# A change to a kernel

A Trainium2 kernel in raw Bass. Each change is traced through the code before it is run; then its result is given, and at the end why.

## The inputs

From the reference program:

~~~python
kernel_name = 'mk_seq_postln_d1_jaxref_r8_d5901f'
_drawn_inputs = setup_inputs
def setup_inputs(seed: int=0):
    np.random.seed(seed)
    _w = jnp.asarray
    def _L0_attn_setup():
        import jax, jax.numpy as jnp
        import numpy as np
        import math
        B, T, C = (2, 256, 256)
        NH, L = (16, 128)
        key = jax.random.key(seed)
        ks = jax.random.split(key, 7)
        s = 0.02
        return {'x': jax.random.normal(ks[0], (B, T, C), dtype=jnp.float32), 'W_lat': jax.random.normal(ks[1], (C, L), dtype=jnp.float32) * s, 'b_lat': jnp.zeros((L,), dtype=jnp.float32), 'W_d': jax.random.normal(ks[2], (C, NH * L), dtype=jnp.float32) * s, 'b_d': jnp.zeros((NH * L,), dtype=jnp.float32), 'W_proj': jax.random.normal(ks[3], (NH * L, C), dtype=jnp.float32) * s, 'b_proj': jnp.zeros((C,), dtype=jnp.float32)}
    _L0_attn_in = _L0_attn_setup()
    def _L0_ffn_setup():
        import jax, jax.numpy as jnp
        import numpy as np
        B, S, D, DFF = (4, 512, 256, 1024)
        CAPACITY_FACTOR = 0.5
        K = int(CAPACITY_FACTOR * S)
        key = jax.random.key(seed)
        ks = jax.random.split(key, 5)
        hidden_states = jax.random.normal(ks[0], (B, S, D), dtype=jnp.float32)
        router_weight = jax.random.normal(ks[1], (D,), dtype=jnp.float32) * 0.02
        router_bias = jnp.zeros((1,), dtype=jnp.float32)
        w1 = jax.random.normal(ks[2], (D, DFF), dtype=jnp.float32) * (1.0 / np.sqrt(D))
        b1 = jnp.zeros((DFF,), dtype=jnp.float32)
        w2 = jax.random.normal(ks[3], (DFF, D), dtype=jnp.float32) * (1.0 / np.sqrt(DFF))
        b2 = jnp.zeros((D,), dtype=jnp.float32)
        return {'hidden_states': hidden_states, 'router_weight': router_weight, 'router_bias': router_bias, 'w1': w1, 'b1': b1, 'w2': w2, 'b2': b2}
    _L0_ffn_in = _L0_ffn_setup()
    _d = {'L0_attn_x': _L0_attn_in['x'], 'L0_attn_W_lat': _L0_attn_in['W_lat'], 'L0_attn_b_lat': _L0_attn_in['b_lat'], 'L0_attn_W_d': _L0_attn_in['W_d'], 'L0_attn_b_d': _L0_attn_in['b_d'], 'L0_attn_W_proj': _L0_attn_in['W_proj'], 'L0_attn_b_proj': _L0_attn_in['b_proj'], 'L0_ffn_router_weight': _L0_ffn_in['router_weight'], 'L0_ffn_router_bias': _L0_ffn_in['router_bias'], 'L0_ffn_w1': _L0_ffn_in['w1'], 'L0_ffn_b1': _L0_ffn_in['b1'], 'L0_ffn_w2': _L0_ffn_in['w2'], 'L0_ffn_b2': _L0_ffn_in['b2']}
    _x0 = _d['L0_attn_x']
    _d['L0_attn_x'] = jax.random.normal(jax.random.fold_in(jax.random.key(seed), 1), (2, 512, 256), dtype=_x0.dtype)
    del _x0
    return _d
def setup_inputs(seed=0):
    import zlib
    import numpy as np
    out = dict(_drawn_inputs(seed))
    spreads = {'L0_attn_b_lat': (0.0, 0.1),
     'L0_attn_b_d': (0.0, 2.0),
     'L0_attn_b_proj': (0.0, 0.1),
     'L0_ffn_b1': (0.0, 0.596),
     'L0_ffn_b2': (0.0, 0.411)}
    factors = {'L0_attn_W_d': 6.639}
    for name, (base, spread) in spreads.items():
        noise = np.random.default_rng([zlib.crc32(name.encode()), seed]).standard_normal(out[name].shape)
        drawn = base * np.exp(spread * noise) if base else spread * noise
        out[name] = jnp.asarray(drawn.astype(out[name].dtype))
    for name, factor in factors.items():
        out[name] = (out[name] * factor).astype(out[name].dtype)
    return out
~~~

## The kernel

This version passes the check below. Parts that the changes do not touch are left out, as marked.

~~~python
import math
from contextlib import ExitStack
import concourse.bass as bass
from concourse import mybir
F32 = mybir.dt.float32
F32R = mybir.dt.float32r
U32 = mybir.dt.uint32
BF16 = mybir.dt.bfloat16
ACT = mybir.ActivationFunctionType
ALU = mybir.AluOpType
P = 128
BATCH, SEQ, DIM = 2, 512, 256
HEADS, LAT = 16, 128
# ... lines 14 to 19 left out
UNITS = BATCH * HEADS
# ... lines 21 to 27 left out
def mk_layer_kernel(nc, x, W_lat, b_lat, W_d, b_d, W_proj, b_proj, router_w, router_b,
                    w1, b1, w2, b2, out):
    with ExitStack() as top:
# ... lines 31 to 53 left out
        B_LAT, B_ONE, BIASES = HEADS, HEADS + 1, HEADS + 1 + FCH
        bias_rows = sb("bias_rows", [BIASES, P])
        bias_cols = sb("bias_cols", [P, BIASES])
# ... lines 57 to 90 left out
        bank = [top.enter_context(nc.psum_tensor(f"bank{i}", [P, 512], F32)) for i in range(6)]
        ps_s3, ps_s2, ps_s10, ps_t0, ps_t1, ps_y = bank
        ps_q, ps_q_first = ps_s3, ps_y
# ... lines 94 to 111 left out
        q_ready, q_first_done, q_hi_done, q_lo_done = (
            sem(n) for n in ("q_ready", "q_first_done", "q_hi_done", "q_lo_done"))
        mask_done = sem("mask_done")
        scores_ready, negmax_done, exp_done, rinv_done = (
            sem(n) for n in ("scores_ready", "negmax_done", "exp_done", "rinv_done"))
        norm_act, norm_dve = sem("norm_act"), sem("norm_dve")
        pt_ready, pt_last_done, pt_hi_done, pt_lo_done = (
            sem(n) for n in ("pt_ready", "pt_last_done", "pt_hi_done", "pt_lo_done"))
# ... lines 120 to 157 left out
        kT_words = [sb(f"kT_words{b}", [P, SEQ], F32R, att) for b in range(BATCH)]
        kT_hi = [sb(f"kT_hi{b}", [P, SEQ], F32R, att) for b in range(BATCH)]
        kT_lo = [sb(f"kT_lo{b}", [P, SEQ], F32R, att) for b in range(BATCH)]
        k_hi = [sb(f"k_hi{b}", [P, TILES - 1, LAT], F32R, att) for b in range(BATCH)]
        k_lo = [sb(f"k_lo{b}", [P, TILES - 1, LAT], F32R, att) for b in range(BATCH)]
        k_last = [sb(f"k_last{b}", [P, LAT], F32, att) for b in range(BATCH)]
        wd_raw = [sb(f"wd_raw{s}", [P, CH, LAT], F32, att) for s in range(2)]
        wd_hi = [sb(f"wd_hi{s}", [P, CH, LAT], F32R, att) for s in range(2)]
        wd_lo = [sb(f"wd_lo{s}", [P, CH, LAT], F32R, att) for s in range(2)]
        wp_raw = [sb(f"wp_raw{s}", [P, DIM], F32, att) for s in range(2)]
        wp_hi = [sb(f"wp_hi{s}", [P, DIM], F32R, att) for s in range(2)]
        wp_lo = [sb(f"wp_lo{s}", [P, DIM], F32R, att) for s in range(2)]
        qT_first = [sb(f"qT_first{s}", [P, P], F32, att) for s in range(2)]
        qT_hi = [sb(f"qT_hi{s}", [P, SEQ], F32R, att) for s in range(2)]
        qT_lo = [sb(f"qT_lo{s}", [P, SEQ], F32R, att) for s in range(2)]
        yT_hi, yT_lo = sb("yT_hi", [P, SEQ], F32R, att), sb("yT_lo", [P, SEQ], F32R, att)
        last_yT_hi, last_yT_lo = sb("last_yT_hi", [P, SEQ], F32R, att), sb("last_yT_lo", [P, SEQ], F32R, att)
        words = ExitStack()
        probs = [sb(f"probs{s}", [P, P_COLS], F32, words) for s in range(2)]
        words.close()
        prob_words = [sb(f"prob_words{s}", [P, P_COLS], F32R, att) for s in range(2)]
        pT_last = sb("pT_last", [P, P], F32, att)
        pT_hi, pT_lo = sb("pT_hi", [P, PT_COLS], F32R, att), sb("pT_lo", [P, PT_COLS], F32R, att)
        att.close()
        xs_hi = sb("xs_hi", [P, BATCH, CH, KEEP], F32R)
        xs_lo = sb("xs_lo", [P, BATCH, CH, KEEP], F32R)
        hid = sb("hid", [P, FCH, KEEP])
        gelu_first = sb("gelu_first", [P, 1])
        hid_hi = sb("hid_hi", [P, BATCH, FCH, KEEP], F32R)
        hid_lo = sb("hid_lo", [P, BATCH, FCH, KEEP], F32R)
        def p_tile(s, j):
            return probs[s][:, P_OFF[j]:P_OFF[j] + (j + 1) * P]
        score_bank = {3: ps_s3[:, :], 2: ps_s2[:, 0:3 * P], 1: ps_s10[:, 2 * P:4 * P], 0: ps_s10[:, 0:P]}
        turns = [([0], ps_t0, ps_t0[:, :], slice(PT_OFF[0], PT_OFF[0] + 4 * P)),
                 ([1], ps_t1, ps_t1[:, 0:3 * P], slice(PT_OFF[1], PT_OFF[1] + 3 * P)),
                 ([3, 2], ps_t0, ps_t0[:, P:3 * P], slice(PT_OFF[2], PT_OFF[2] + 2 * P))]
        def yT_of(at):
            return (last_yT_hi, last_yT_lo) if at.fixed == UNITS + 1 else (yT_hi, yT_lo)
        class Period:
            def __init__(self, p, fixed, turn):
                self.p, self.fixed, self.turn = p, fixed, turn
            def live(self, k):
                return 0 <= self.fixed + k < UNITS
            def batch(self, k):
                return (self.fixed + k) // HEADS
            def place(self, k):
                return (self.fixed + k) % 2
            def use(self, k):
                return self.turn + (self.fixed + k) // 2
            def head(self, k):
                return self.p + (k - self.batch(k) * HEADS)
        LOOPS = [(3, 5)]
        LAST = UNITS + 2
        def periods(eng, body):
            p = -1
            for first, times in LOOPS + [(LAST, 0)]:
                for q in range(p, first):
                    body(Period(q, q, 0))
                if times:
                    with eng.Fori(0, times) as i:
                        for q in range(first, first + 2):
                            body(Period(i * 2 + q, q, i))
                p = first + 2 * times
        WAKING, AWAKE = 6, 2
        CONSTS = 7
        AT_OUT = HEADS + 1
# ... lines 224 to 229 stand in the diff
            return x1[:, b * TILES:(b + 1) * TILES, :]
        hidden_banks = [[ps_s10[:, 0:KEEP], ps_s2[:, 0:KEEP], ps_s3[:, 0:KEEP]],
                        [ps_out[:, 0, :], ps_out[:, 2, :], ps_s2[:, 0:KEEP], ps_s3[:, 0:KEEP]]]
        def hidden_bank(b, f):
            return hidden_banks[b][f % len(hidden_banks[b])]
        def net_bank(b, r):
            return ((ps_y, ps_s10), (ps_t0, ps_t1))[b][r][:, 0:DIM]
        def chosen_bank(c):
            return (ps_s3, ps_s2)[c][:, 0:KEEP]
        def picked_words(b, r, a, n):
            return picked[:, b, r, a:a + n].bitcast(F32)
        def gate(b, r):
            return picked_words(b, r, GATE, 1)
        ps_kT = ps_out[:, 0:2, :].rearrange("p a d -> p (a d)")
        ps_ks = (ps_out[:, 2:4, :].rearrange("p a d -> p (a d)"), ps_y[:, :])
        block = top.enter_context(nc.Block())
        @block.sync
        def _(sp):
            wd = W_d.rearrange("(c p) n -> p c n", p=P)
            def load_wd(unit, place, head):
                wait(sp, wd_split, unit - 1)
                sp.dma_start(wd_raw[place][:], wd[:, :, bass.ds(head * LAT, LAT)]).then_inc(wd_in[place], 16)
            def load_wp(unit, place, head):
                wait(sp, wp_split, unit - 1)
                sp.dma_start(wp_raw[place][:], W_proj[bass.ds(head * LAT, LAT), :]).then_inc(wp_in[place], 16)
            def load_x(b):
                for j in range(0, TILES, 2):
                    sp.dma_start(x_nat[:, b * TILES + j:b * TILES + j + 2, :],
                                 x[b, j * P:(j + 2) * P].rearrange("(j p) d -> p j d", p=P)).then_inc(x_in[b][j // 2], 16)
            load_x(0)
            sp.dma_start(wlat_raw[:], W_lat.rearrange("(c p) l -> p c l", p=P)).then_inc(wlat_in, 16)
            load_wd(0, 0, 0)
            sp.dma_start(bias_rows[0:HEADS, :], b_d.rearrange("(h l) -> h l", l=LAT)).then_inc(bias_in, 16)
            sp.dma_start(bias_rows[B_LAT:B_LAT + 1, :], b_lat.rearrange("(a l) -> a l", a=1)).then_inc(bias_in, 16)
            sp.dma_start(bias_rows[B_ONE:B_ONE + FCH, :], b1.rearrange("(f l) -> f l", l=P)).then_inc(bias_in, 16)
            load_wd(1, 1, 1)
            load_x(1)
            load_wp(0, 0, 0)
            for dst, src in ((bproj_all, b_proj), (b2_all, b2), (rw_all, router_w), (rb_all, router_b)):
                n = src.shape[0]
                sp.dma_start(dst[:], src.rearrange("(a n) -> a n", a=1).broadcast_to([P, n])).then_inc(rows_in, 16)
            def load_picked(b):
                sp.wait_ge(pushed[b], 16 * TILES)
                sp.dma_start(picked[:, b].bitcast(F32), ranked[b][0:KEEP, :].rearrange("(r p) d -> p r d", p=P)
                             ).then_inc(picked_in[b], 16)
            def period(at):
                if at.live(3) and at.fixed >= -1:
                    load_wd(at.p + 3, at.place(3), at.head(3))
                if at.live(0) and at.fixed >= 1:
                    load_wp(at.p, at.place(0), at.head(0))
                if at.fixed == AT_REST_2:
                    load_picked(0)
                if at.fixed == 1:
                    sp.dma_start(wf_raw[:, 0:W2_AT].rearrange("p (c f) -> p c f", c=CH),
                                 w1.rearrange("(c p) f -> p c f", p=P)).then_inc(w1_in, 16)
                    sp.dma_start(wf_raw[:, W2_AT:].rearrange("p (f d) -> p f d", f=FCH),
                                 w2.rearrange("(f p) d -> p f d", p=P)).then_inc(w2_in, 16)
            def store_all(b):
                for half in range(2):
                    t = slice(b * TILES + 2 * half, b * TILES + 2 * half + 2)
                    sp.wait_ge(ln_done[b], TILES + 2 * half + 2)
                    sp.dma_start(out[b, 2 * half * P:(2 * half + 2) * P].rearrange("(j p) d -> p j d", p=P),
                                 z_all[:, t, :]).then_inc(stored[b], 16)
            periods(sp, period)
            store_all(0)
            load_picked(1)
# ... lines 296 to 300 left out
        def _(pe):
# ... lines 302 to 306 left out
            def turn_x(b):
                for half in range(2):
                    pe.wait_ge(x_in[b][half], 16)
                    for c in range(CH):
                        dst = (ps_t0, ps_t1)[c]
# ... lines 312 to 343 left out
            def turn_k(b):
                pe.wait_ge(kT_done, b + 1)
                if b:
                    pe.wait_ge(y_lo_done, AT_K - 1)
# ... lines 348 to 365 left out
            last.then_inc(q_ready, 1)
# ... lines 367 to 384 left out
            def scores(at, js):
                p, b, s = at.p, at.batch(0), at.place(0)
# ... lines 387 to 392 left out
                for j in js:
# ... lines 394 to 402 left out
                    else:
                        wait(pe, q_first_done, p + 1)
                        last = pe.matmul(dst, qT_first[s][:, :], kT[b][:, 0:P], start=True, stop=True)
                    if j != 1:
                        last.then_inc(scores_ready, 1)
            def turn(at, n):
                p, s = at.p, at.place(-1)
# ... lines 410 to 424 left out
            def queries(at):
                b, s = at.batch(1), at.place(1)
                wait(pe, wd_split, at.p + 2)
                if at.fixed == 0:
                    pe.wait_ge(q_lo_done, 1)
                    pe.wait_ge(q_first_done, 1)
                else:
                    wait(pe, negmax_done, at.p * 4 + 1)
                dst = ps_q_first if at.fixed == 0 else ps_q
# ... lines 434 to 436 left out
                last.then_inc(q_ready, 1)
            def project(at):
                b, s = at.batch(-2), at.place(-2)
                y_hi, y_lo = yT_of(at)
                head = at.fixed - 2 - b * HEADS
                wait(pe, wp_split, at.p - 1)
                wait(pe, y_lo_done, at.p - 1)
                if head == 0:
# ... lines 445 to 447 left out
                for j in range(TILES):
                    t = slice(j * P, (j + 1) * P)
                    if b and head == 0 and j % 2 == 0:
                        pe.wait_ge(x_seeded, j // 2 + 1)
                    last = product(ps_out[:, j, :], (y_hi[:, t], y_lo[:, t]), (wp_hi[s][:, :], wp_lo[s][:, :]),
                                   b == 0 and head == 0 and j % 2 == 0, head == HEADS - 1, True)
# ... lines 454 to 456 left out
            def values(at):
# ... lines 458 to 464 left out
                if at.fixed == AT_K:
# ... lines 466 to 472 left out
                wait(pe, pt_last_done, p)
                pe.matmul(ps_y[:, SEQ - P:], k_last[b][:, :], pT_last[:, :], start=False, stop=True).then_inc(y_ready, 1)
# ... lines 475 to 509 left out
            def hidden(b, fs):
                for f in fs:
                    if f == 0:
# ... lines 513 to 515 left out
                        else:
                            pe.wait_ge(wf_split, len(WF_PERIODS))
                            pe.wait_ge(negmax_done, 4 * UNITS)
# ... lines 519 to 527 left out
            def net_out(b, r, fs=range(FCH)):
                for f in fs:
                    if f == 0:
# ... lines 531 to 534 left out
                        else:
                            pe.wait_ge(y_lo_done, UNITS)
                    if r == 0:
                        pe.wait_ge(hid_split[b], f + 1)
                    w = slice(W2_AT + f * DIM, W2_AT + (f + 1) * DIM)
                    t = slice(r * P, (r + 1) * P)
                    last = product(net_bank(b, r), (hid_hi[:, b, f, t], hid_lo[:, b, f, t]),
                                   (wf_hi[:, w], wf_lo[:, w]), f == 0, f == FCH - 1)
                    if f == FCH - 1:
                        last.then_inc(net_ready[b], 1)
            def period(at):
                if at.fixed == 0:
                    first_scores()
                elif at.live(0):
                    scores(at, (3, 2))
                if at.fixed == UNITS:
                    hidden(0, range(0, 1))
                if at.live(-1):
                    turn(at, 0)
                    turn(at, 1)
                if at.fixed == AT_K:
                    turn_k(1)
                if at.fixed == AT_PICKED:
                    turn_picked()
                if at.live(0):
                    scores(at, (1, 0))
                if at.fixed == 0:
                    turn_k(0)
                if at.live(1) and at.fixed >= 0:
                    queries(at)
                if at.live(1):
                    if at.live(-1):
                        turn(at, 2)
                    if at.fixed == 0:
                        project_k_second()
                    if at.live(-2):
                        project(at)
                elif at.live(0):
                    project(at)
                    turn(at, 2)
                elif at.live(-1):
                    hidden(0, range(1, 3))
                    turn(at, 2)
                if at.live(-1):
                    values(at)
                if at.fixed in (UNITS, UNITS + 1):
                    project(at)
                if at.fixed in (AT_TURN, AT_RANK):
                    pe.wait_ge(pt_lo_done, at.p * 3 - 1)
                if at.fixed == AT_TURN:
                    turn_scores(0, ps_t1)
                if at.fixed == AT_RANK:
                    rank_cols(0, ps_t1)
            periods(pe, period)
            hidden(0, range(3, FCH))
            net_out(0, 0, range(0, 2))
            turn_scores(1, ps_t0)
            net_out(0, 0, range(2, FCH))
            rank_cols(1, ps_t1)
            net_out(0, 1, range(0, 4))
            gather(0)
            net_out(0, 1, range(4, 5))
            gather(1)
            net_out(0, 1, range(5, FCH))
            hidden(1, range(FCH))
            for r in range(RCH):
                net_out(1, r)
        @block.scalar
        def _(act):
            def split_queries(k, place, head, period):
# ... lines 605 to 611 stand in the diff
                act.activation(qT_hi[place][:, P:], src[:, P:], ACT.Identity, bias=bias,
                               scale=1.0).then_inc(q_hi_done, 1)
            def x_high(b):
                for c in range(CH):
                    act.wait_ge(x_turned, CH * b + c + 1)
                    act.copy(xT_hi[b][:, c, :], (ps_t0, ps_t1)[c][:, :]).then_inc(x_hi_done, 1)
            def kT_high(b):
                if b:
                    act.wait_ge(kT_done, 2)
                    act.copy(kT_hi[1][:, :], kT[1][:, :]).then_inc(kT_hi_done, 1)
                else:
                    act.wait_ge(kT_ready, 1)
                    act.activation(kT_hi[0][:, :], ps_kT, ACT.Identity, bias=bias_cols[:, B_LAT:B_LAT + 1],
                                   scale=1.0).then_inc(kT_hi_done, 1)
            def kT_bias(b):
                if b:
                    act.wait_ge(kT_ready, 2)
                else:
                    act.wait_ge(kT_split, 1)
                act.activation(kT[b][:, :], ps_kT, ACT.Identity, bias=bias_cols[:, B_LAT:B_LAT + 1],
                               scale=1.0).then_inc(kT_done, 1)
            def k_high(b):
                act.wait_ge(k_turned, b + 1)
                act.copy(k_last[b][:, :], ps_ks[b][:, SEQ - P:]).then_inc(k_last_done, 1)
                act.copy(k_hi[b][:, :, :], ps_ks[b][:, 0:SEQ - P].rearrange("p (j l) -> p j l", l=LAT)).then_inc(k_hi_done, 1)
            x_high(0)
            act.wait_ge(wd_in[0], 16)
            act.copy(wd_hi[0][:], wd_raw[0][:]).then_inc(wd_hi_done, 1)
            act.wait_ge(bias_done, 1)
            kT_high(0)
            split_queries(0, 0, 0, -1)
            kT_bias(0)
            x_high(1)
            def exps(at, js):
                s = at.place(0)
                for j in js:
                    wait(act, negmax_done, at.p * 4 + 4 - j)
                    act.activation(p_tile(s, j), p_tile(s, j), ACT.Exp, bias=negmax[:, s, j:j + 1],
                                   scale=-1.0, accum_out=sums[:, s, j:j + 1]).then_inc(exp_done, 1)
            def turned(at, n):
                wait(act, pt_ready, at.p * 3 - 2 + n)
                if n == 2 and at.fixed != UNITS:
                    act.copy(pT_last[:, :], ps_t0[:, 0:P]).then_inc(pt_last_done, 1)
                act.copy(pT_hi[:, turns[n][3]], turns[n][2]).then_inc(pt_hi_done, 1)
            def period(at):
                p = at.p
                if at.live(-2):
                    wait(act, y_ready, p - 1)
                    if at.fixed != UNITS + 1:
                        wait(act, proj_done, p - 2)
                    act.copy(yT_of(at)[0][:, :], ps_y[:, :]).then_inc(y_hi_done, 1)
                if at.fixed - 1 == AT_TURN:
                    row_of_scores(0, ps_t1)
                if at.fixed == AT_STATS:
                    seed(0)
                if at.live(-1):
                    wait(act, y_ready, p - 1)
                    turned(at, 0)
                    turned(at, 1)
                if at.fixed == AT_K:
                    k_high(1)
                if at.fixed == AT_PICKED:
                    act.wait_ge(gathered[0], 1)
                    act.mul(xs_hi[:, 0, :, :].rearrange("p c k -> p (c k)"), ps_y[:, :], 0.5).then_inc(xs_hi_done[0], 1)
                if at.fixed == UNITS:
                    act.wait_ge(consts, CONSTS)
# ... lines 678 to 683 stand in the diff
                    exps(at, (2,))
                if at.fixed == 1:
                    turned(at, 2)
                if at.live(1) and at.fixed >= 0:
                    split_queries(p + 1, at.place(1), at.head(1), at.fixed)
                if at.live(-1) and at.fixed != 1:
                    turned(at, 2)
                if at.fixed == UNITS:
                    gelu(0, 0)
# ... lines 693 to 700 stand in the diff
                if at.fixed == 0:
                    k_high(0)
                if at.fixed == AT_K - 1:
                    kT_high(1)
            def seed(half):
                act.wait_ge(out_taken, half + 1)
                act.wait_ge(x1_started, BATCH)
                act.copy(ps_out[:, 2 * half:2 * half + 2, :],
                         x1[:, TILES + 2 * half:TILES + 2 * half + 2, :]).then_inc(x_seeded, 1)
            def x1_high(half):
                act.wait_ge(ln_done[1], 2 * half + 2)
                act.copy(x1_hi[:, 2 * half:2 * half + 2, :],
                         x1[:, TILES + 2 * half:TILES + 2 * half + 2, :]).then_inc(x1_hi_done, 1)
            def row_of_scores(b, src):
                act.wait_ge(score_turned[b], 1)
                if b == 0:
                    act.copy(score_row[:, :], src[:, :]).then_inc(score_row_done[b], 1)
                act.activation(half_tanh[:, b, :], score[:, b, :], ACT.Tanh, bias=0.0, scale=0.5).then_inc(tanh_done[b], 1)
            def gelu(b, f):
                act.wait_ge(hid_ready[b], f + 1)
                if b:
                    act.wait_ge(hid_split[0], f + 1)
                act.activation(hid[:, f, :], hidden_bank(b, f), ACT.Gelu_apprx_tanh,
                               bias=bias_cols[:, B_ONE + f:B_ONE + f + 1], scale=1.0).then_inc(gelu_done[b], 1)
            def hidden_high(b, f):
                act.wait_ge(gelu_done[b], f + 1)
                act.copy(hid_hi[:, b, f, :], hid[:, f, :]).then_inc(hid_hi_done[b], 1)
            def hidden_layer(b, first):
                for f in range(first, FCH):
                    gelu(b, f)
                    if f > first:
                        hidden_high(b, f - 1)
                hidden_high(b, FCH - 1)
            def chosen():
                for c in range(CH):
                    act.wait_ge(gathered[1], c + 1)
                    act.mul(xs_hi[:, 1, c, :], chosen_bank(c), 0.5).then_inc(xs_hi_done[1], 1)
            periods(act, period)
            hidden_high(0, 0)
            hidden_high(0, 1)
            gelu(0, 2)
            hidden_high(0, 2)
            hidden_layer(0, 3)
            row_of_scores(1, ps_t0)
            for half in range(2):
                x1_high(half)
            chosen()
            hidden_layer(1, 0)
            act.activation(root_first[:, :], eps[:, 0:1], ACT.Sqrt)
            for r in range(RCH):
                act.wait_ge(sum_done[1], r + 1)
                act.activation(squared[:, r, :], z[:, 1, r, :], ACT.Square, bias=z_sum[:, 1, r:r + 1],
                               scale=-float(DIM), accum_out=squares[:, r:r + 1]).then_inc(squares_done, 1)
                act.wait_ge(squares_done, r + 1)
                act.activation(deviation[:, r:r + 1], squares[:, r:r + 1], ACT.Sqrt, bias=eps[:, 0:1],
# ... lines 756 to 769 stand in the diff
                dve.tensor_tensor(xT_lo[b][:, c, :], (ps_t0, ps_t1)[c][:, :],
                                  xT_hi[b][:, c, :].bitcast(F32), ALU.subtract).then_inc(x_split, 1)
            def kT_low(b):
                dve.wait_ge(kT_hi_done, b + 1)
                if b:
                    dve.tensor_tensor(kT_lo[1][:, :], kT[1][:, :], kT_hi[1][:, :].bitcast(F32),
                                      ALU.subtract).then_inc(kT_split, 1)
                else:
                    dve.scalar_tensor_tensor(kT_lo[0][:, :], ps_kT, bias_cols[:, B_LAT:B_LAT + 1],
                                             kT_hi[0][:, :].bitcast(F32), ALU.add, ALU.subtract).then_inc(kT_split, 1)
            def k_low(b):
                dve.wait_ge(k_hi_done, b + 1)
                dve.tensor_tensor(k_lo[b][:, :, :], ps_ks[b][:, 0:SEQ - P].rearrange("p (j l) -> p j l", l=LAT),
                                  k_hi[b][:, :, :].bitcast(F32), ALU.subtract).then_inc(k_split, 1)
            dve.wait_ge(wlat_in, 16)
            dve.tensor_copy(wlat_hi[:], wlat_raw[:]).then_inc(wlat_hi_done, 1)
            for c in range(CH):
                x_low(0, c)
            dve.wait_ge(bias_turned, 1)
            dve.tensor_copy(bias_cols[:, :], ps_s2[:, 0:BIASES]).then_inc(bias_done, 1)
            dve.wait_ge(bias_done, 1)
            kT_low(0)
            queries_low(0, 0, 0, -1)
            dve.wait_ge(mask_done, 1)
            def maxima(at, js):
                s = at.place(0)
                for j in js:
                    dve.tensor_tensor_reduce(p_tile(s, j), score_bank[j], mask_row[:, (TILES - 1 - j) * P:],
                                             -SCALE, -MASKED, ALU.add, ALU.min,
                                             accum_out=negmax[:, s, j:j + 1]).then_inc(negmax_done, 1)
            def turned(at, n):
                wait(dve, pt_hi_done, at.p * 3 - 2 + n)
                _, _, src, dst = turns[n]
                dve.tensor_tensor(pT_lo[:, dst], src, pT_hi[:, dst].bitcast(F32), ALU.subtract).then_inc(pt_lo_done, 1)
                if n == 2 and at.fixed == UNITS:
                    wait(dve, y_ready, UNITS - 1)
                    dve.tensor_copy(pT_last[:, :], ps_t0[:, 0:P]).then_inc(pt_last_done, 1)
            def period(at):
                p = at.p
                if at.fixed - 1 == AT_RANK:
# ... lines 810 to 821 stand in the diff
                if at.fixed == AT_STATS:
                    take_out(1)
                if at.live(0):
                    wait(dve, scores_ready, p * 3 + 2)
                if at.live(-1):
                    turned(at, 0)
                if at.live(0):
                    maxima(at, (2,))
                    if at.fixed == 0:
                        x_low(1, 0)
                        x_low(1, 1)
                    wait(dve, scores_ready, p * 3 + 3)
                if at.live(-1):
                    turned(at, 1)
                if at.fixed == AT_K:
                    k_low(1)
                if at.fixed == AT_PICKED:
                    dve.wait_ge(xs_hi_done[0], 1)
                    dve.scalar_tensor_tensor(xs_lo[:, 0, :, :].rearrange("p c k -> p (c k)"), ps_y[:, :], 0.5,
                                             xs_hi[:, 0, :, :].rearrange("p c k -> p (c k)").bitcast(F32),
                                             ALU.mult, ALU.subtract).then_inc(xs_split[0], CH)
                if at.live(0):
# ... lines 844 to 849 stand in the diff
                if at.live(-1) and at.fixed != 1:
                    turned(at, 2)
                s = at.place(0)
                if at.live(0):
                    wait(dve, exp_done, p * 4 + 4)
                    dve.reciprocal(rinv[:, s, :], sums[:, s, :]).then_inc(rinv_done, 1)
                if at.live(0):
                    wait(dve, rinv_done, p + 1)
                    for j in (2, 1, 0):
                        dve.tensor_scalar(p_tile(s, j), p_tile(s, j), rinv[:, s, j:j + 1], None,
# ... lines 860 to 865 stand in the diff
                    aggregate(0, 0, (2, 3))
                    variance(0, 0, 0)
                    variance(0, 0, 1)
                if at.fixed == AT_DOTS:
                    router_dots(0, (0,))
                if at.fixed == AT_SCORE:
                    router_dots(0, (2,))
                if at.fixed == AT_TURN:
                    router_scores(0)
                if at.fixed == AT_COMPARE:
                    compare(0, (0,))
                if at.fixed == AT_COMPARE_2:
                    compare(0, (2,))
                if at.fixed == AT_RANK:
                    layernorm_apply(0, 0, (2,))
                if at.fixed == AT_PUSH:
                    layernorm_stats(0, 1, (0,))
                if at.fixed == AT_REST:
                    layernorm_stats(0, 1, (2,))
                if at.fixed == AT_REST_2:
                    aggregate(0, 1, range(TILES))
# ... lines 887 to 894 stand in the diff
                if at.fixed == AT_OUT:
                    take_out(0)
                if at.fixed == AT_STATS:
                    layernorm_stats(0, 0, (0, 1))
                if at.fixed == AT_STATS_2:
                    layernorm_stats(0, 0, (3,))
                    aggregate(0, 0, (0, 1))
                if at.fixed == AT_DOTS:
                    router_dots(0, (1,))
                if at.fixed == AT_SCORE:
                    router_dots(0, (3,))
                if at.fixed == AT_TURN:
                    layernorm_apply(0, 0, (0, 1))
                if at.fixed == AT_COMPARE:
                    compare(0, (1,))
                    gates(0)
                if at.fixed == AT_COMPARE_2:
                    compare(0, (3,))
                    losses(0)
                if at.fixed == AT_RANK:
                    layernorm_apply(0, 0, (3,))
                if at.fixed == AT_PUSH:
                    layernorm_stats(0, 1, (1,))
                if at.fixed == AT_REST:
                    layernorm_stats(0, 1, (3,))
                if at.fixed == UNITS:
                    layernorm_apply(0, 1, range(TILES))
            def take_out(half):
                dve.wait_ge(proj_done, HEADS)
                dve.wait_ge(x1_started, 1)
                t = slice(2 * half, 2 * half + 2)
                dve.tensor_tensor(x1[:, t, :], ps_out[:, t, :], x1[:, t, :], ALU.add).then_inc(out_taken, 1)
            def rows_of(b, which, j):
                if b and which == 0:
                    return ps_out[:, j, :]
                return z[:, b, j, :] if which == 2 else x1[:, b * TILES + j, :]
            def layernorm_stats(b, which, tiles):
                for j in tiles:
                    if which == 0 and b:
                        dve.wait_ge(*((proj_done, UNITS) if j > 1 else (proj_half, 1)))
                    elif which == 0:
                        dve.wait_ge(out_taken, j // 2 + 1)
                    elif which == 1:
                        dve.wait_ge(ln_done[b], j + 1)
                    else:
                        dve.wait_ge(sum_done[b], j + 1)
                    dve.bn_stats(st[:, which * BATCH + b, j, :], rows_of(b, which, j)).then_inc(stats_done[b], 1)
            def aggregate(b, which, tiles):
                k = which * BATCH + b
                for j in tiles:
                    dve.wait_ge(stats_done[b], which * TILES + j + 1)
                    dve.bn_aggr(mv[:, k, j, :], st[:, k, j, :]).then_inc(aggr_done[b], 1)
            def variance(b, which, half):
                k = which * BATCH + b
                dve.wait_ge(aggr_done[b], which * TILES + 2 * half + 2)
                t = slice(2 * half, 2 * half + 2)
                if which:
                    dve.tensor_scalar(ve[:, k, t], mv[:, k, t, 1], EPS, None, ALU.add).then_inc(var_done[b], 1)
                else:
                    dve.tensor_scalar(ve[:, k, t], mv[:, k, t, 1], EPS, 0.25, ALU.add, ALU.mult).then_inc(var_done[b], 1)
            def layernorm_apply(b, which, tiles):
                k = which * BATCH + b
                dve.wait_ge(rstd_done[b], 2 * which + tiles[-1] // 2 + 1)
                if which == 0:
                    dve.wait_ge(dots_done[b], tiles[-1] + 1)
                for j in tiles:
# ... lines 961 to 971 left out
            def router_scores(b):
                dve.wait_ge(dots_done[b], TILES)
                dve.wait_ge(rstd_done[b], 2)
                for j in range(TILES):
                    dve.tensor_scalar(score[:, b, j:j + 1], dots[:, b, j:j + 1], rstd[:, b, j:j + 1], rb_all[:, 0:1],
                                      ALU.mult, ALU.add).then_inc(score_done[b], 1)
            def compare(b, tiles):
# ... lines 979 to 984 left out
                row = ps_t0 if b else score_row
# ... lines 986 to 992 left out
            def ranks(b, src):
# ... lines 994 to 996 left out
                dve.tensor_tensor(dst, src[:, 0:TILES], lost[:, b, :], ALU.add).then_inc(rank_done[b], 1)
# ... lines 998 to 1005 left out
            def gates(b):
                dve.wait_ge(tanh_done[b], 1)
                dve.tensor_scalar(x1_row[:, b * TILES:(b + 1) * TILES, GATE], half_tanh[:, b, :], 0.5, 0.5,
                                  ALU.mult, ALU.add).then_inc(gate_done[b], 1)
# ... lines 1010 to 1014 left out
            def add_up(b, r):
                dve.wait_ge(z_begun[b], r + 1)
                dve.wait_ge(net_ready[b], r + 1)
                dve.scalar_tensor_tensor(z[:, b, r, :], net_bank(b, r), gate(b, r), z[:, b, r, :], ALU.mult, ALU.add,
                                         accum_out=z_sum[:, b, r:r + 1]).then_inc(sum_done[b], 1)
            periods(dve, period)
# ... lines 1021 to 1063 left out
            for r in range(RCH):
                dve.scalar_tensor_tensor(z[:, 1, r, :], b2_all[:, :], gate(1, r), picked_words(1, r, 0, DIM),
                                         ALU.mult, ALU.add).then_inc(z_begun[1], 1)
# ... lines 1067 to 1074 left out
            def last_apply(r):
                dve.wait_ge(last_rstd_done, r + 1)
                dve.wait_ge(minus_mean_done, r + 1)
                dve.tensor_scalar(z[:, 1, r, :], z[:, 1, r, :], minus_mean[:, r:r + 1], rstd[:, 2 * BATCH + 1, r:r + 1],
                                  ALU.add, ALU.mult).then_inc(ln_done[1], 1)
# ... lines 1080 to 1087 left out
        def _(pool):
            def split(hi, lo, src, hi_done, split_done, number):
                nothing = zero[0:src.shape[0], 0:src.free_size()]
                if len(src.shape) == 3:
                    nothing = nothing.rearrange("p (a c) -> p a c", a=src.shape[1])
                pool.tensor_tensor(hi, src, nothing, ALU.add).then_inc(hi_done, 1)
                wait(pool, hi_done, number + 1)
                pool.tensor_tensor(lo, src, hi.bitcast(F32), ALU.subtract).then_inc(split_done, 1)
            def split_wd(unit, place, use):
                wait(pool, wd_in[place], (use + 1) * 16)
                wait(pool, q_ready, unit - 1)
                split(wd_hi[place][:], wd_lo[place][:], wd_raw[place][:], wd_hi_done, wd_split, unit)
# ... lines 1100 to 1105 left out
            pool.tensor_tensor(ident_r[:, :], ident[:, :], zero[:, 0:P], ALU.add).then_inc(ident_r_done, 1)
# ... lines 1107 to 1118 left out
            def period(at):
                if at.live(-1):
                    wait(pool, norm_dve, at.p * 3)
                if at.live(2):
                    split_wd(at.p + 2, at.place(2), at.use(2))
                if at.live(-1):
                    s = at.place(-1)
# ... lines 1126 to 1156 left out
            def start_x1(b):
# ... lines 1158 to 1160 left out
                pool.tensor_tensor(x1_of(b), x_nat[:, b * TILES:(b + 1) * TILES, :],
                                   bproj_all[:, :].unsqueeze(1).broadcast_to([P, TILES, DIM]),
                                   ALU.add).then_inc(x1_started, 1)
# ... lines 1164 to 1174 left out
            def push(b):
# ... lines 1176 to 1178 left out
                for j in range(TILES):
                    pool.wait_ge(ln_done[b], j + 1)
                    pool.indirect_dma_start(ranked[b], bass.IndirectOffsetOnAxis(ap=rank_no[:, b, j:j + 1], axis=0),
                                            x1_row[:, b * TILES + j, :], None).then_inc(pushed[b], 16)
            def begin_z():
                pool.wait_ge(picked_in[0], 16)
                pool.wait_ge(rows_in, 64)
                for r in range(RCH):
                    pool.tensor_scalar(z[:, 0, r, :], b2_all[:, :], gate(0, r), None, ALU.mult).then_inc(b2_gated, 1)
                    pool.wait_ge(b2_gated, r + 1)
                    pool.tensor_tensor(z[:, 0, r, :], z[:, 0, r, :], picked_words(0, r, 0, DIM),
                                       ALU.add).then_inc(z_begun[0], 1)
            def put_back(b, r):
                pool.wait_ge(stored[b], 32)
                pool.wait_ge(ln_done[b], 2 * TILES + r + 1)
                pool.indirect_dma_start(out.rearrange("b s d -> (b s) d"),
                                        bass.IndirectOffsetOnAxis(ap=picked[:, b, r, ROW_NO:ROW_NO + 1].bitcast(U32), axis=0),
# ... lines 1196 to 1200 left out
            periods(pool, period)
# ... lines 1202 to 1233 left out
~~~

## The check

Each version is built for the chip and then run in the instruction-level simulator with its race detector on. The run must end, and the outputs must be finite and agree with the reference within bounds. A version can fail by a data race, a semaphore race, a deadlock, NaN or inf, wrong values, a read of memory that it has not written, or a refusal by the build. The simulator fills memory that was never written with NaN and refuses most reads of bytes that still belong to an earlier tile.

## Change 1, to the kernel above

~~~diff
--- before.py
+++ after.py
@@ -224,6 +224,7 @@
         (AT_STATS, AT_STATS_2, AT_VARIANCE, AT_DOTS, AT_SCORE, AT_TURN, AT_COMPARE, AT_COMPARE_2, AT_RANK,
          AT_PUSH, AT_REST, AT_REST_2, AT_PICKED) = range(AT_OUT + 1, AT_OUT + 14)
         AT_K = 14
+        LATE = (2, AT_STATS_2, AT_COMPARE_2, AT_REST_2)
         WF_PERIODS = range(13, 29)
         WF_PART = WF_COLS // len(WF_PERIODS)
         def x1_of(b):
@@ -605,7 +606,7 @@
                 wait(act, q_ready, k + 1)
                 wait(act, scores_ready, k * 3 - 3)
                 bias = bias_cols[:, bass.ds(head, 1)]
-                if period > 0:
+                if period > 1:
                     act.activation(qT_first[place][:, :], ps_q[:, 0:P], ACT.Identity, bias=bias,
                                    scale=1.0).then_inc(q_first_done, 1)
                 src = ps_q_first if period <= 0 else ps_q
@@ -678,6 +679,8 @@
                     act.activation(gelu_first[:, :], zero[:, 0:1], ACT.Gelu_apprx_tanh)
                 if at.live(0):
                     exps(at, (3,))
+                if at.fixed == 2:
+                    kT_bias(1)
                 if at.fixed == AT_STATS:
                     seed(1)
                 if at.live(0):
@@ -693,8 +696,6 @@
                     gelu(0, 1)
                 if at.live(0):
                     exps(at, (1, 0))
-                    if at.fixed == 1:
-                        kT_bias(1)
                     wait(act, rinv_done, p + 1)
                     act.mul(p_tile(at.place(0), 3), p_tile(at.place(0), 3),
                             rinv[:, at.place(0), 3:4]).then_inc(norm_act, 1)
@@ -756,14 +757,16 @@
                                scale=1.0 / DIM ** 3).then_inc(deviation_done, 1)
         @block.vector
         def _(dve):
+            def queries_first(place, head, src):
+                dve.tensor_scalar(qT_first[place][:, :], src[:, 0:P], bias_cols[:, bass.ds(head, 1)], None,
+                                  ALU.add).then_inc(q_first_done, 1)
             def queries_low(k, place, head, period):
                 src = ps_q_first if period <= 0 else ps_q
                 wait(dve, q_hi_done, k + 1)
                 dve.scalar_tensor_tensor(qT_lo[place][:, P:], src[:, P:], bias_cols[:, bass.ds(head, 1)],
                                          qT_hi[place][:, P:].bitcast(F32), ALU.add, ALU.subtract).then_inc(q_lo_done, 1)
                 if period <= 0:
-                    dve.tensor_scalar(qT_first[place][:, :], src[:, 0:P], bias_cols[:, bass.ds(head, 1)], None,
-                                      ALU.add).then_inc(q_first_done, 1)
+                    queries_first(place, head, src)
             dve.memset(still[:, :], 0.0).then_inc(still_filled, 1)
             def x_low(b, c):
                 dve.wait_ge(x_hi_done, CH * b + c + 1)
@@ -810,12 +813,14 @@
                     ranks(0, ps_t1)
                 if at.live(0):
                     wait(dve, scores_ready, p * 3 + 1)
+                if at.fixed in LATE:
+                    maxima(at, (3,))
                 if at.live(-2):
                     wait(dve, y_hi_done, p - 1)
                     y_hi, y_lo = yT_of(at)
                     dve.tensor_tensor(y_lo[:, :], ps_y[:, :], y_hi[:, :].bitcast(F32),
                                       ALU.subtract).then_inc(y_lo_done, 1)
-                if at.live(0):
+                if at.live(0) and at.fixed not in LATE:
                     maxima(at, (3,))
                 if at.fixed == 1:
                     k_low(0)
@@ -844,6 +849,8 @@
                     maxima(at, (1, 0))
                 middle_piece(at)
                 if at.fixed == 1:
+                    dve.wait_ge(q_ready, 3)
+                    queries_first(at.place(1), at.head(1), ps_q)
                     turned(at, 2)
                 if at.live(1) and at.fixed >= 0:
                     queries_low(p + 1, at.place(1), at.head(1), at.fixed)
@@ -860,6 +867,8 @@
                                           ALU.mult).then_inc(norm_dve, 1)
                 last_piece(at)
             def middle_piece(at):
+                if at.fixed == AT_K + 1:
+                    kT_low(1)
                 if at.fixed == AT_STATS_2:
                     layernorm_stats(0, 0, (2,))
                 if at.fixed == AT_VARIANCE:
@@ -887,8 +896,6 @@
                     variance(0, 1, 0)
                     variance(0, 1, 1)
             def last_piece(at):
-                if at.fixed == AT_K + 1:
-                    kT_low(1)
                 if at.fixed == AT_OUT - 1:
                     dve.wait_ge(rows_in, 64)
                     dve.tensor_scalar(rw_half[:, :], rw_all[:, :], 0.5, None, ALU.mult).then_inc(rw_halved, 1)
~~~

### Trace

1. Hunks in the diff's order.
- `LATE = (2, AT_STATS_2, AT_COMPARE_2, AT_REST_2)`. AT_OUT is 17, so the tuple is (2, 19, 25, 29).
- Scalar `split_queries`: the `qT_first` copy is gated by `period > 1`. Touches `qT_first`, `q_first_done` and `ps_q`, which is `ps_s3`.
- `kT_bias(1)` enters Scalar period 2 after `exps(at, (3,))` and leaves the end of period 1. Touches `ps_kT` (`ps_out`), `kT[1]`, `kT_done`.
- Vector gets `queries_first`, called from `queries_low` when `period <= 0`.
- `maxima(at, (3,))` goes ahead of the `y_lo` subtract in LATE periods. Touches `ps_s3`, `probs`, `negmax`, `negmax_done`.
- Vector period 1: a wait on `q_ready` 3, then `queries_first`, ahead of `turned(at, 2)`.
- `kT_low(1)` goes from `last_piece` to `middle_piece` in period 15. Touches `kT_lo[1]`, `kT_split`.

2. Which periods are unrolled? `LOOPS = [(3, 5)]` unrolls p = -1..2, loops fixed 3 and 4 over p = 3..12, and unrolls 13..33. The values 1, 2, 15, 19, 25 and 29 are all unrolled with p equal to fixed, so constant waits such as 3 are met only once.

3. LATE maxima: may `ps_s3` and `probs[s]` be touched that early? `wait(dve, scores_ready, p * 3 + 1)` stands just above, 7 in period 2 and 58 in period 19. Each unit gives three increments (j = 3, 2, 0), so 7 is unit 2's first one, its j = 3 group.
The old reader of `probs[0]` is the PE turn of unit 0, in period 1, ahead of those matmuls on the PE queue. The Trainium skill's TensorE page says matmuls start and complete in program order, so the increment covers that reader. `negmax[:, s, 3]` was last read by the exps of unit p-2, and the queue already waited on `exp_done` p*4+4 there. The `negmax_done` order stays 3, 2, 1, 0. Nothing is lost here.

4. Can the later `y_lo` block anything? It waits on `y_hi_done` p-1. Scalar makes that at the head of its period from `y_ready`, with no wait on this period's maxima. The moved instruction adds no wait either, so no cycle forms.

5. `kT_bias(1)` in period 2: does its own wait resolve? `act.wait_ge(kT_ready, 2)` is fed by `project_k_second` in PE period 0, long before, so it cannot hang. The readers of `kT[1]` are Scalar `kT_high(1)` in period 13, which waits on `kT_done` 2, and batch 1 scores and `turn_k(1)` (`kT_done` 2).
The PE's `project` in period 2 with `head == 0` overwrites `ps_out[:, 0]`. Formerly the bias read came before Scalar's `norm_act` for unit 1. Now the only cover would be the lines under `if head == 0:`, which are left out. The printed `wp_split` and `y_lo_done` waits do not cover the move. This stays undecided.

6. `kT_low(1)` in period 15: it waits on `kT_hi_done` 2, produced at the end of Scalar period 13. It reads `kT[1]` and `kT_hi[1]` in SBUF. Its consumer is scores of unit 16 in period 16. Moving it earlier in Vector's period 15 brings no new unmet wait.

7. `q_first_done` now has increments 1, 2 and 3 from Vector and the rest from Scalar. Could Scalar's increment for unit 3 satisfy the PE's wait for 3? That wait, `wait(pe, q_first_done, p + 1)` with p = 2, precedes `queries` of period 2 on the PE. Scalar's unit 3 copy needs that `queries` through `q_ready` 4. No alternative increment can meet the wait.

8. Does Vector's `q_ready` 3 wait hang? PE `queries` in period 1 waits on `wd_split` 3 and `negmax_done` 5. The fifth maximum is unit 1's j = 3, done earlier on the Vector queue. Earlier PE work, turns 0 and 1 and scores (1, 0), shows no need of Vector's `turned(at, 2)`. The wait is satisfiable.

9. `qT_first[0]` is overwritten for unit 2. Its previous reader is the j = 0 score of unit 0, a PE matmul ahead of the matmul that gives `q_ready` 3. That WAR closes. The operands are legal: one PSUM tensor, a [P, 1] pointer scalar, SBUF output in fp32.
`scores(at, (3, 2))` later overwrites `ps_s3`; Vector's first-block read precedes `queries_low` on the same FIFO queue, so `q_lo_done` 3 would carry it. Whether the PE waits there is in left-out lines.

10. What else reads `ps_s3` while Vector runs `queries_first(at.place(1), at.head(1), ps_q)`? Scalar period 1 runs `turned(at, 2)` and then `split_queries(2, 0, 2, 1)`. That waits on `q_ready` 3 and `scores_ready` 3, then issues `act.activation(qT_hi[place][:, P:], src[:, P:], ...)` with `src = ps_q`, because period is 1.
So both engines read bank `ps_s3` on all four quadrants: Vector columns 0 to 127, Scalar columns 128 to 511. Both are released by the same `q_ready` value.

11. Does any semaphore order the two? Vector's read increments `q_first_done` to 3; no Scalar line waits on that. Scalar's read increments `q_hi_done`; Vector waits on it only in `queries_low`, after the new read.
Between `q_ready` 3 and its activation, Scalar waits on `pt_ready` 3, from PE turn 2, issued right after `queries`. Tiles 3 and 2 of unit 0 were normalised in period 0, and `ps_t0` was freed by Vector's `turned(at, 0)`, earlier than `queries_first`. Turn 2's own waits are left out, but nothing printed makes it depend on Vector's new read. `turned(at, 2)` on Vector comes after the read and waits for Scalar, the wrong direction.

12. Is the pair harmless because both are reads of disjoint columns? The skill's PSUM page says that Scalar and Vector reading one bank and quadrant together raise `PSUM_COLLISION`, disjoint columns included, and that the readers mostly get wrong data. Before the change the pair was serialised: Scalar took the first block itself, then Vector waited on `q_hi_done`. `kT_bias(0)` likewise waits on `kT_split` 1 before rereading `ps_kT`.
Scalar's pT copies may usually delay its read past Vector's, but that is timing and not an order.

13. Forecast: the first fault met should be the unordered pair on bank `ps_s3` in period 1, Vector's `queries_first` against Scalar's `qT_hi` activation. It holds on every schedule as a missing order and is a PSUM bank conflict. The `ps_out` overwrite in period 2 is possible, but rests on unseen lines, and would also be a race. Deadlock and semaphore faults were not found. A pass would need read-against-read bank sharing to go unflagged.

Verdict before the run: it fails with a data race (chance of passing: 30 in 100).

### Result

The version failed with a data race.

~~~text
PsumBankConflict: PSUM bank conflict (core 0): Activation READ(bank0) and the earlier DVE READ(bank0) both use PSUM bank 0, partitions 0-31, and nothing orders them: the earlier instruction is DVE instruction #36 and engine Activation is only synchronized with DVE instructions through #30.
Prior Instruction I-3104 : DVE TensorScalarPtr wait:S[q_ready]>=3 out=[dt.float32@qT_first0_set:[[128, 128], [1, 128]]] in=[dt.float32@bank0_set:[[512, 128], [1, 128]], dt.float32@bias_cols_set+2:[[25, 128], [1, 1]]] op0=AluOpType.add reverse0=False op1=AluOpType.bypass reverse1=False apply_transpose=False is_tensor_scalar_addr=False is_scalar_tensor_tensor=False is_tensor_tensor_scan=False negate_second_output=False  update:S[q_first_done]++1
Current Instruction I-2312 : ACT Activation wait:S[scores_ready]>=3 out=[dt.float32r@qT_hi0_set+128:[[512, 128], [1, 384]]] in=[dt.float32@bank0_set+128:[[512, 128], [1, 384]], dt.float32@bias_cols_set+2:[[25, 128], [1, 1]], 1, 0] func=ActivationFunctionType.Identity  update:S[q_hi_done]++1
~~~

## Trying a fix

Steps 10 to 12 found this: DVE I-3104 is `queries_first`, Activation I-2312 is unit 2's `qT_hi` read of bank0. Scalar must wait for `q_first_done` 3. Step 5's moved `kT_bias(1)` likewise needs `kT_done` 2 before `project`, where no printed wait covers it.

~~~diff
--- before.py
+++ after.py
@@ -444,4 +444,5 @@
                 wait(pe, y_lo_done, at.p - 1)
                 if head == 0:
+                    pe.wait_ge(kT_done, 2)
                     if b == 0:
                         pe.wait_ge(k_split, 1)
@@ -607,4 +608,6 @@
                 wait(act, scores_ready, k * 3 - 3)
                 bias = bias_cols[:, bass.ds(head, 1)]
+                if period == 1:
+                    act.wait_ge(q_first_done, 3)
                 if period > 1:
                     act.activation(qT_first[place][:, :], ps_q[:, 0:P], ACT.Identity, bias=bias,
~~~

Vector's third increment of `q_first_done` comes from the bank0 read itself, and Scalar's own increments follow its wait, so the pair is ordered without a semaphore race. Vector reaches that read without needing Scalar's `split_queries` of period 1. `kT_done` 2 needs only PE work ahead of `project` in period 2, so neither wait closes a cycle. At worst the second is redundant. The remaining risk is a fault resting on left-out waits or shared memory. Chance of passing: 83 in 100.

The patched version passed the check.

The pass confirms that Scalar's wait for `q_first_done` 3 cures the conflict and keeps Vector's early read; that wait gives up the overlap of the two reads. The `kT_done` wait answers a guess at left-out lines and was not tested alone. The forecast's "needs only PE work" is false: Scalar's `kT_bias(1)` makes `kT_done` 2, behind Vector's `negmax_done` 9. The patched version was not run on a chip.

## Why change 1 failed

The deciding rule stands in the message and in the Trainium skill's PSUM page: two engines on one bank and quadrant need an order, even for two reads of disjoint columns. Before the change Scalar made both its reads on one in-order queue, and Vector read only after `q_hi_done`. On a chip the overlap, when it occurs, raises `PSUM_COLLISION` and colliding readers mostly get wrong data; this kernel was not run there.

The trace in hindsight. Steps 10 to 12 decided it. Step 5's list of the readers of `kT[1]` is incomplete, since Vector's `kT_low(1)` reads it too, as step 6 says; the forecast does not rest on that list.

Steps 9 and 11 touched left-out lines and said so or kept to what was printed. Step 3's reader of `probs[0]` in `turn` and step 5's `project_k_second` as the source of `kT_ready` 2 rest on left-out lines without saying so. Step 5's "only cover" is too strong, since other left-out PE lines ahead of `project` could hold a wait. The second suspicion, `kT_bias(1)` in period 2 against `project` on `ps_out`, is ordered in the patched version by the PE's wait for `kT_done` 2. Whether a left-out line already ordered it stays undecided by the printed lines.

The LATE maxima and the early `kT_low(1)` stand in the patched version as the change put them, and it passed. Step 9's doubt about Vector's first-block read is not settled by a printed PE line. That read now precedes Scalar's `qT_hi` activation as well as `queries_low`, so a PE wait on either `q_hi_done` 3 or `q_lo_done` 3 would carry it.

To carry over. When a PSUM access moves from one engine to another, check that semaphores, directly or through a chain, order it against every other engine's access to that bank and quadrant, reads of disjoint columns included; two waits on the same producer value give no order between the waiters.
